# A change to a kernel

A Trainium2 kernel in Tile for eight cores. Each change is traced through the code before it is run; then its result is given, and at the end why.

## The inputs

From the reference program:

~~~python
kernel_name = 'mk_vit_tower_d1_tok_img2048_r4_c12fca'
~~~

The reference program's inputs, by name, type and shape, before any split over the cores:

~~~text
x: bfloat16 [8, 256, 64, 2]
L0_tok_log_dt: bfloat16 [256]
L0_tok_B_ri: bfloat16 [256, 64, 2]
L0_tok_inv_A_real: bfloat16 [256, 64]
L0_tok_A_imag: bfloat16 [256, 64]
L0_attn_w_in: bfloat16 [2048, 512]
L0_attn_w_param: bfloat16 [2064, 512]
L0_attn_w_out: bfloat16 [512, 1024]
L0_ffn_Wr: bfloat16 [32, 512]
L0_ffn_br: bfloat16 [32]
L0_ffn_W1: bfloat16 [32, 256, 512]
L0_ffn_W2: bfloat16 [32, 512, 256]
L0_ffn_Ws1: bfloat16 [512, 512]
L0_ffn_Ws2: bfloat16 [512, 512]
~~~

## The kernel

This version passes the check below.

~~~python
import concourse.bass as bass
import concourse.tile as tile
from concourse import mybir
from concourse.masks import make_identity
from concourse.kernels.custom_comms.mesh import tile_mesh_allgather_device, tile_mesh_alltoall_device
BF = mybir.dt.bfloat16
F32 = mybir.dt.float32
AF = mybir.ActivationFunctionType
ALU = mybir.AluOpType
GROUPS = [list(range(8))]
CORES = ("core_a", "core_b", "hbm")
CT_ = 128
def input_shard_spec():
    return {
        "x": (None, CORES, None, None),
        "L0_tok_log_dt": (CORES,),
        "L0_tok_B_ri": (CORES, None, None),
        "L0_tok_inv_A_real": (CORES, None),
        "L0_tok_A_imag": (CORES, None),
        "L0_ffn_W1": (CORES, None, None),
        "L0_ffn_W2": (CORES, None, None),
    }
def kernel(tc, ins, outs):
    nc = tc.nc
    out = outs[0]
    V, G, S, T = nc.vector, nc.gpsimd, nc.scalar, nc.tensor
    S.preload_act_table_set("natural_log_exp_and_others")
    from contextlib import ExitStack
    with ExitStack() as es:
        cst = es.enter_context(tc.sbuf_pool(name="cst", bufs=1))
        wts = es.enter_context(tc.sbuf_pool(name="wts", bufs=1))
        act = es.enter_context(tc.sbuf_pool(name="act", bufs=1))
        lp = es.enter_context(tc.sbuf_pool(name="lp", bufs=1))
        xgp = es.enter_context(tc.sbuf_pool(name="xgp", bufs=2))
        drp = es.enter_context(tc.tile_pool(name="drp", bufs=2, space=bass.MemoryType.DRAM))
        eatt = ExitStack()
        atw = eatt.enter_context(tc.sbuf_pool(name="atw", bufs=1))
        cx = act.tile([128, 2, 128], BF, name="cx")
        nar = act.tile([16, 2, 64], BF, name="nar")
        nai = act.tile([16, 2, 64], BF, name="nai")
        nb = act.tile([16, 2, 64, 2], BF, name="nb")
        ldt = act.tile([128, 16], BF, name="ldt")
        brb = cst.tile([128, 32], BF, name="brb")
        for a in range(2):
            nc.sync.dma_start(cx[:, a, :], ins["x"][:, a * 16:(a + 1) * 16].rearrange("c h n r -> c h (n r)"))
        nc.gpsimd.dma_start(nai[:], ins["L0_tok_A_imag"].rearrange("(a h) n -> h a n", a=2))
        nc.scalar.dma_start(nar[:], ins["L0_tok_inv_A_real"].rearrange("(a h) n -> h a n", a=2))
        nc.scalar.dma_start(nb[:], ins["L0_tok_B_ri"].rearrange("(a h) n r -> h a n r", a=2))
        for a in range(2):
            nc.gpsimd.dma_start(ldt[a * 64:(a + 1) * 64, :],
                                ins["L0_tok_log_dt"][a * 16:(a + 1) * 16].unsqueeze(0).to_broadcast([64, 16]))
        nc.scalar.dma_start(brb[:], ins["L0_ffn_br"][:].unsqueeze(0).to_broadcast([128, 32]))
        w_inT = atw.tile([128, 4, 2048], BF, name="w_inT")
        wbc = atw.tile([128, 4, 2, 1024], BF, name="wbc")
        wdt = atw.tile([128, 4, 16], BF, name="wdt")
        w_outT = atw.tile([128, 8, 512], BF, name="w_outT")
        wrT = wts.tile([128, 4, 32], BF, name="wrT")
        w1T = wts.tile([128, 4, 1024], BF, name="w1T")
        w2T = wts.tile([128, 2, 2048], BF, name="w2T")
        ws1T = wts.tile([128, 4, 512], BF, name="ws1T")
        ws2T = wts.tile([128, 4, 512], BF, name="ws2T")
        ident = cst.tile([128, 128], BF, name="ident")
        make_identity(nc, ident[:])
        identf = cst.tile([16, 16], F32, name="identf")
        V.tensor_copy(identf[:], ident[:16, :16])
        epsb = cst.tile([128, 1], F32, name="epsb")
        V.memset(epsb[:], 1.0e-5)
        onesd = cst.tile([128, 128], BF, name="onesd")
        V.memset(onesd[:], 1.0 / 512.0)
        selS = cst.tile([72, 8], BF, name="selS")
        V.memset(selS[:], 0.0)
        for k in range(3):
            V.tensor_copy(selS[32 * k:32 * k + 8, :], ident[32 * k:32 * k + 8, 32 * k:32 * k + 8])
        cmask = cst.tile([128, 2, 64], BF, name="cmask")
        V.memset(cmask[:], 0.0)
        for par in range(2):
            rows = slice(64 * par, 64 * par + 64)
            G.affine_select(out=cmask[rows], in_=cmask[rows], pattern=[[1, 2], [2, 64]], compare_op=ALU.is_ge,
                            fill=1.0e30, base=-par, channel_multiplier=-2)
        hT = act.tile([128, 8, 4, 32], BF, name="hT")
        PE, PL = mybir.EngineType.PE, mybir.EngineType.Pool
        with tc.sbuf_pool(name="tk", bufs=1) as tk, tc.psum_pool(name="tkp", bufs=1) as tkp, \
                tc.manual_schedule(engines={PL}):
            w_parT = tk.tile([128, 4, 2064], BF, name="w_parT")
            nc.sync.dma_start_transpose(w_parT[:], ins["L0_attn_w_param"][:, :])
            nc.sync.dma_start_transpose(w_inT[:], ins["L0_attn_w_in"][:, :])
            nc.sync.dma_start_transpose(w_outT[:], ins["L0_attn_w_out"][:, :])
            pT = tkp.tile([128, 320], BF, name="pT")
            for i, src in enumerate((nar[:].rearrange("h a n -> h (a n)"), nai[:].rearrange("h a n -> h (a n)"),
                                     nb[:, :, :, 0].rearrange("h a n -> h (a n)"),
                                     nb[:, :, :, 1].rearrange("h a n -> h (a n)"))):
                T.transpose(pT[:, i * 16:(i + 1) * 16], src, ident[:16, :16])
            cxv = cx[:].rearrange("p a (n r) -> p (a n) r", r=2)
            for r in range(2):
                T.transpose(pT[:, 64 + 128 * r:192 + 128 * r], cxv[:, :, r], ident[:])
            prm = tk.tile([128, 4, 16], F32, name="prm")
            V.tensor_copy(prm[:].rearrange("p a h -> p (a h)"), pT[:, 0:64])
            dt = tk.tile([128, 16], F32, name="dt")
            ex = tk.tile([128, 16], F32, name="ex")
            S.activation(dt[:], ldt[:], AF.Exp)
            S.activation(ex[:], prm[:, 0, :], AF.Exp)
            cc = tk.tile([128, 2, 8, 16], BF, name="cc")
            cn = tk.tile([128, 2, 8, 16], BF, name="cn")
            S.copy(cc[:, 0].rearrange("p c h -> p (c h)"), pT[:, 64:192])
            S.mul(cc[:, 1].rearrange("p c h -> p (c h)"), pT[:, 192:320], -1.0)
            S.mul(cn[:, 0].rearrange("p c h -> p (c h)"), pT[:, 192:320], -1.0)
            S.mul(cn[:, 1].rearrange("p c h -> p (c h)"), pT[:, 64:192], -1.0)
            def t16(n):
                return tk.tile([128, 16], F32, name=n)
            u, v, u2, v2, p_, pp, den, rr, q_ = (t16(n) for n in ("u", "v", "u2", "v2", "p_", "pp", "den", "rr", "q_"))
            stt = V.scalar_tensor_tensor
            stt(u[:], ex[:], -0.5, dt[:], op0=ALU.mult, op1=ALU.mult)
            stt(v[:], prm[:, 1, :], 0.5, dt[:], op0=ALU.mult, op1=ALU.mult)
            V.tensor_mul(v2[:], v[:], v[:])
            V.tensor_scalar(p_[:], u[:], -1.0, 1.0, op0=ALU.mult, op1=ALU.add)
            V.tensor_mul(pp[:], p_[:], p_[:])
            V.tensor_add(den[:], pp[:], v2[:])
            V.reciprocal(rr[:], den[:])
            V.tensor_mul(u2[:], u[:], u[:])
            V.tensor_add(q_[:], u2[:], v2[:])
            V.tensor_scalar(q_[:], q_[:], -1.0, 1.0, op0=ALU.mult, op1=ALU.add)
            DP = [tk.tile([128, 2, 16], F32, name="dp%d" % k) for k in range(9)]
            V.tensor_mul(DP[0][:, 0, :], q_[:], rr[:])
            stt(DP[0][:, 1, :], v[:], 2.0, rr[:], op0=ALU.mult, op1=ALU.mult)
            for k in range(1, 9):
                sq = tk.tile([128, 2, 16], F32, name="sq%d" % k)
                P = DP[k - 1]
                V.tensor_mul(sq[:], P[:], P[:])
                stt(DP[k][:, 1, :], P[:, 0, :], 2.0, P[:, 1, :], op0=ALU.mult, op1=ALU.mult)
                V.tensor_sub(DP[k][:, 0, :], sq[:, 0, :], sq[:, 1, :])
            sw, psw, vsw, ga, gb_ = (t16(n) for n in ("sw", "psw", "vsw", "ga", "gb_"))
            GP = tk.tile([128, 2, 4, 16], F32, name="GP")
            stt(sw[:], dt[:], 2.0, rr[:], op0=ALU.mult, op1=ALU.mult)
            G.tensor_mul(psw[:], p_[:], sw[:])
            G.tensor_mul(vsw[:], v[:], sw[:])
            G.tensor_mul(ga[:], prm[:, 2, :], psw[:])
            G.tensor_mul(gb_[:], prm[:, 3, :], vsw[:])
            G.tensor_sub(GP[:, 0, 0, :], ga[:], gb_[:])
            G.tensor_mul(ga[:], prm[:, 2, :], vsw[:])
            G.tensor_mul(gb_[:], prm[:, 3, :], psw[:])
            G.tensor_add(GP[:, 1, 0, :], ga[:], gb_[:])
            QF = tk.tile([128, 2, 16, 16], F32, name="QF")
            QB = tk.tile([128, 2, 128, 16], BF, name="QB")
            V.memset(QF[:, 0, 0, :], 1.0)
            V.memset(QF[:, 1, 0, :], 0.0)
            for k in range(7):
                m = 1 << k
                big = m >= 32
                Q, dty = (QB, BF) if big else (QF, F32)
                if big:
                    d = tk.tile([128, 2, 16], BF, name="db%d" % k)
                    V.tensor_copy(d[:], DP[k][:])
                else:
                    d = DP[k]
                if m == 16:
                    V.tensor_copy(QB[:, :, 0:16, :], QF[:])
                out_ = QF if m < 16 else QB
                t1 = tk.tile([128, 2, m, 16], dty, name="qa%d" % k)
                t2 = tk.tile([128, 2, m, 16], dty, name="qb%d" % k)
                dre = d[:, 0, :].unsqueeze(1).unsqueeze(1).to_broadcast([128, 2, m, 16])
                dim = d[:, 1, :].unsqueeze(1).to_broadcast([128, m, 16])
                V.tensor_mul(t1[:], Q[:, :, 0:m, :], dre)
                V.tensor_mul(t2[:, 0, :, :], Q[:, 1, 0:m, :], dim)
                V.tensor_mul(t2[:, 1, :, :], Q[:, 0, 0:m, :], dim)
                V.tensor_sub(out_[:, 0, m:2 * m, :], t1[:, 0], t2[:, 0])
                V.tensor_add(out_[:, 1, m:2 * m, :], t1[:, 1], t2[:, 1])
            for i in range(2):
                m = 1 << i
                d = DP[7 + i]
                g1 = tk.tile([128, 2, m, 16], F32, name="g1%d" % i)
                g2 = tk.tile([128, 2, m, 16], F32, name="g2%d" % i)
                G.tensor_mul(g1[:], GP[:, :, 0:m, :], d[:, 0, :].unsqueeze(1).unsqueeze(1).to_broadcast([128, 2, m, 16]))
                G.tensor_mul(g2[:, 0], GP[:, 1, 0:m, :], d[:, 1, :].unsqueeze(1).to_broadcast([128, m, 16]))
                G.tensor_mul(g2[:, 1], GP[:, 0, 0:m, :], d[:, 1, :].unsqueeze(1).to_broadcast([128, m, 16]))
                G.tensor_sub(GP[:, 0, m:2 * m, :], g1[:, 0], g2[:, 0])
                G.tensor_add(GP[:, 1, m:2 * m, :], g1[:, 1], g2[:, 1])
            GN = tk.tile([128, 2, 4, 16], BF, name="GN")
            G.tensor_copy(GN[:], GP[:])
            CP = tk.tile([128, 2, 4, 8, 16], BF, name="CP")
            c1 = tk.tile([128, 2, 4, 8, 16], BF, name="c1")
            c2 = tk.tile([128, 2, 4, 8, 16], BF, name="c2")
            for r in range(2):
                G.tensor_mul(c1[:, r], GN[:, 0].unsqueeze(2).to_broadcast([128, 4, 8, 16]),
                             cc[:, r].unsqueeze(1).to_broadcast([128, 4, 8, 16]))
                G.tensor_mul(c2[:, r], GN[:, 1].unsqueeze(2).to_broadcast([128, 4, 8, 16]),
                             cn[:, r].unsqueeze(1).to_broadcast([128, 4, 8, 16]))
            G.tensor_add(CP[:], c1[:], c2[:])
            for k in range(4):
                wv = w_parT[:, k, :].rearrange("p (h j) -> p h j", j=129)
                for b in range(2):
                    S.copy(wbc[:, k, b, :].rearrange("p (h d) -> p h d", d=64), wv[:, :, 1 + 64 * b:65 + 64 * b])
                S.copy(wdt[:, k, :], wv[:, :, 0])
            send1 = tk.tile([128, 8, 4, 32], BF, name="send1")
            pks = [tkp.tile([128, 16, 4, 8], F32, name="pk%d" % hh) for hh in range(2)]
            for h in range(16):
                for r in range(2):
                    for hh in range(2):
                        rows = slice(hh * 64, hh * 64 + 64)
                        T.matmul(pks[hh][:, h, :, :], QB[rows, r, :, h], CP[rows, r, :, :, h], start=(r == 0), stop=(r == 1))
            for hh in range(2):
                (V.tensor_copy if hh == 0 else S.copy)(
                    send1[:, :, :, hh * 16:(hh + 1) * 16].rearrange("p c a h -> p c a h"),
                    pks[hh][:].rearrange("p h a c -> p c a h"))
            tile_mesh_alltoall_device(tc, hT[:].rearrange("p r a h -> p r (a h)"),
                                      send1[:].rearrange("p c a h -> p c (a h)"), replica_groups=GROUPS)
        nc.sync.dma_start_transpose(wrT[:], ins["L0_ffn_Wr"][:, :])
        nc.sync.dma_start_transpose(ws1T[:], ins["L0_ffn_Ws1"][:, :])
        nc.sync.dma_start_transpose(w1T[:], ins["L0_ffn_W1"].rearrange("e m d -> (e m) d"))
        nc.sync.dma_start_transpose(w2T[:], ins["L0_ffn_W2"].rearrange("e d m -> (e d) m"))
        nc.sync.dma_start_transpose(ws2T[:], ins["L0_ffn_Ws2"][:, :])
        h2b = act.tile([128, 4, 256], BF, name="h2b")
        hs = act.tile([128, 4, 256], BF, name="hs")
        xs = act.tile([128, 2, 4 * CT_], BF, name="xs")
        zero = act.tile([8, 256], F32, name="zero")
        V.memset(zero[:], 0.0)
        ps_ = es.enter_context(tc.psum_pool(name="psm", bufs=1))
        psa = es.enter_context(tc.psum_pool(name="psa", bufs=2))
        at = eatt.enter_context(tc.sbuf_pool(name="at", bufs=2))
        atl = eatt.enter_context(tc.sbuf_pool(name="atl", bufs=4))
        def pt_a(shape, dt=F32, i=0):
            return ps_.tile(shape, dt, name="pa%d" % i, tag="pa%d" % i)
        def pt_b(shape, dt=F32):
            return psa.tile(shape, dt, name="pb", tag="pb")
        def pt_c(i, shape, dt=F32):
            return ps_.tile(shape, dt, name="pc%d" % i, tag="pc%d" % i)
        st_ = [dict() for _ in range(2)]
        def ln1(ch):
            d_ = st_[ch]
            hv = d_["hv"] = hT[:, 4 * ch:4 * ch + 4, :, :].rearrange("p r a h -> p a r h")
            st = pt_c(ch, [128, 2, 128])
            cen = at.tile([128, 4, 128], F32, name="cen1")
            sq = at.tile([128, 4, 128], BF, name="sqr1")
            rstd = at.tile([128, 128], F32, name="rstd1")
            for a in range(4):
                T.matmul(st[:, 0, :], onesd[:], hv[:, a], start=(a == 0), stop=(a == 3))
            for a in range(4):
                V.tensor_tensor(cen[:, a, :].rearrange("p (r h) -> p r h", r=4), hv[:, a],
                                st[:, 0, :].rearrange("p (r h) -> p r h", r=4), op=ALU.subtract)
            S.activation(sq[:], cen[:], AF.Square)
            yield
            for a in range(4):
                T.matmul(st[:, 1, :], onesd[:], sq[:, a, :], start=(a == 0), stop=(a == 3))
            S.activation(rstd[:], st[:, 1, :], AF.Ln, bias=epsb[:])
            S.activation(rstd[:], rstd[:], AF.Exp, scale=-0.5)
            xn1 = d_["xn1"] = at.tile([128, 4, 128], BF, name="xn1")
            V.tensor_mul(xn1[:], cen[:], rstd[:].unsqueeze(1).to_broadcast([128, 4, 128]))
            yield
            pd = pt_c(2 + ch, [128, 16])
            for k in range(4):
                T.matmul(pd[:], xn1[:, k, :], wdt[:, k, :], start=(k == 0), stop=(k == 3))
            ab = at.tile([128, 16], F32, name="ab")
            sp = at.tile([128, 16], F32, name="sp")
            spz = d_["spz"] = at.tile([8, 256], F32, name="spz")
            S.activation(ab[:], pd[:], AF.Abs)
            S.activation(ab[:], ab[:], AF.Exp, scale=-1.0)
            S.activation(ab[:], ab[:], AF.Ln, bias=1.0)
            V.scalar_tensor_tensor(sp[:], pd[:], 0.0, ab[:], op0=ALU.max, op1=ALU.add)
            nc.gpsimd.dma_start(spz[:].rearrange("z (t h) -> z t h", h=16), sp[:])
        def proj(ch):
            d_ = st_[ch]
            xn1 = d_["xn1"]
            XT = at.tile([128, 128, 8], BF, name="XT")
            BT = d_["BT"] = at.tile([128, 128, 8], BF, name="BT")
            CT = d_["CT"] = at.tile([128, 128, 8], BF, name="CT")
            CS = d_["CS"] = at.tile([128, 128, 8], BF, name="CS")
            SR = d_["SR"] = at.tile([128, 128, 8], BF, name="SR")
            Xp = d_["Xp"] = at.tile([128, 16, 64], BF, name="Xp")
            dst_ = {"x": XT, "r": SR, "b": BT, "c": CT}
            turn = -1
            for nm, g in (("r", 0), ("b", 0), ("r", 1), ("b", 1), ("c", 0), ("c", 1), ("x", 0), ("x", 1)):
                dst = dst_[nm]
                if True:
                    turn += 1
                    if ch == 0 and turn % 4 >= 2:
                        pp = pt_b([128, 4, 128])
                    else:
                        pp = pt_a([128, 4, 128], i=turn % 2)
                    for q in range(4):
                        o = (4 * g + q) * 128
                        for k in range(4):
                            if nm == "x":
                                w = w_inT[:, k, o:o + 128]
                            elif nm == "r":
                                w = w_inT[:, k, 1024 + o:1152 + o]
                            else:
                                w = wbc[:, k, 0 if nm == "b" else 1, o:o + 128]
                            T.matmul(pp[:, q, :], w, xn1[:, k, :], start=(k == 0), stop=(k == 3))
                    dv = dst[:, :, 4 * g:4 * g + 4].rearrange("p t h -> p h t")
                    if nm == "r":
                        e1 = at.tile([128, 4, 128], F32, name="e1")
                        S.activation(e1[:], pp[:], AF.Exp, scale=-1.0)
                        S.activation(e1[:], e1[:], AF.Ln, bias=1.0)
                        S.activation(e1[:], e1[:], AF.Exp, scale=-1.0)
                        V.tensor_tensor(dv, pp[:], e1[:], op=ALU.mult)
                    elif g == 0:
                        V.tensor_copy(dv, pp[:])
                    else:
                        S.copy(dv, pp[:])
                if (nm, g) == ("c", 1):
                    V.tensor_copy(CS[0:64], CT[64:128])
                    V.tensor_copy(CS[64:128], CT[0:64])
                yield
            XTf = XT[:].rearrange("p t h -> p (t h)")
            pxt = pt_c(3, [128, 16, 64], BF) if ch == 0 else pt_a([128, 16, 64], BF)
            for zt in range(16):
                for par in range(2):
                    rows = slice(64 * par, 64 * par + 64)
                    T.transpose(pxt[rows, zt, :], XTf[rows, zt * 64:(zt + 1) * 64], ident[rows, rows])
            V.tensor_copy(Xp[:], pxt[:])
        def decay(ch):
            d_ = st_[ch]
            spz = d_["spz"]
            Ss = at.tile([8, 256], F32, name="Ss")
            S3 = d_["S3"] = at.tile([72, 256], BF, name="S3")
            r1 = at.tile([8, 256], F32, name="r1")
            r2 = at.tile([8, 256], F32, name="r2")
            r1b = at.tile([8, 256], BF, name="r1b")
            Scol = d_["Scol"] = at.tile([128, 2, 8], F32, name="Scol")
            G.memset(S3[:], 0.0)
            V.tensor_tensor_scan(Ss[:], spz[:], zero[:], 0.0, op0=ALU.add, op1=ALU.add)
            V.tensor_copy(S3[0:8, :], Ss[:])
            V.tensor_sub(r1[:], Ss[:], S3[0:8, :])
            V.tensor_copy(S3[32:40, :], r1[:])
            V.tensor_copy(r1b[:], r1[:])
            V.tensor_sub(r2[:], r1[:], r1b[:])
            V.tensor_copy(S3[64:72, :], r2[:])
            psc = pt_c(2 + ch, [128, 2, 8])
            Sv = Ss[:].rearrange("z (j q par) -> z j q par", j=2, par=2)
            for j in range(2):
                for par in range(2):
                    T.matmul(psc[64 * par:64 * par + 64, j, :], Sv[:, j, :, par], identf[:8, :8], start=True, stop=True)
            V.tensor_copy(Scol[:], psc[:])
        def ssd(ch):
            d_ = st_[ch]
            BT, CT, CS, SR, Xp, S3, Scol = (d_[k] for k in ("BT", "CT", "CS", "SR", "Xp", "S3", "Scol"))
            S3v = S3[:].rearrange("z (j q par) -> z par j q", j=2, par=2)
            Bf, Cf, Csf = (t_[:].rearrange("p t h -> p (t h)") for t_ in (BT, CT, CS))
            yT = d_["yT"] = at.tile([128, 128, 8], BF, name="yT")
            yf = yT[:].rearrange("p t h -> p (t h)")
            srf = SR[:].rearrange("p t h -> p (t h)")
            py = [None, None]
            for zp in range(4):
                Ls, scs = [], []
                for z in (2 * zp, 2 * zp + 1):
                    pl = pt_b([128, 3, 2, 64])
                    sb = selS[:, z:z + 1].to_broadcast([72, 128])
                    for blk, j, diag in ((0, 0, True), (1, 1, False), (2, 1, True)):
                        T.matmul(pl[:, blk], sb, S3v[:, :, j, :], start=True, stop=not diag)
                        if diag:
                            T.matmul(pl[:, blk], ident[:], cmask[:], start=False, stop=True)
                    L = atl.tile([128, 3, 2, 64], BF, name="L")
                    S.activation(L[:, 0:2], pl[:, 0:2], AF.Exp, scale=-1.0, bias=Scol[:, 0, z:z + 1])
                    S.activation(L[:, 2], pl[:, 2], AF.Exp, scale=-1.0, bias=Scol[:, 1, z:z + 1])
                    Ls.append(L)
                yield
                for i, z in enumerate((2 * zp, 2 * zp + 1)):
                    sp_ = pt_c(i, [128, 3, 2, 64])
                    q = z * 128
                    for pi in range(2):
                        for pj in range(2):
                            rows = slice(64 * pj, 64 * pj + 64)
                            C_ = Cf if pi == pj else Csf
                            T.matmul(sp_[rows, 0:2, pi, :], Bf[rows, q:q + 64], C_[rows, q:q + 128], start=True, stop=True)
                        for pj in range(2):
                            rows = slice(64 * pj, 64 * pj + 64)
                            C_ = Cf if pi == pj else Csf
                            T.matmul(sp_[rows, 2, pi, :], Bf[rows, q + 64:q + 128], C_[rows, q + 64:q + 128],
                                     start=True, stop=True)
                    sc = atl.tile([128, 3, 2, 64], BF, name="sc")
                    V.tensor_mul(sc[:], sp_[:], Ls[i][:])
                    scs.append(sc)
                yield
                zq = zp // 2
                if zp % 2 == 0:
                    py[zq] = pt_c(2 + zq, [128, 4, 128])
                for i, z in enumerate((2 * zp, 2 * zp + 1)):
                    sc = scs[i]
                    for par in range(2):
                        o = py[zq][64 * par:64 * par + 64, z % 4, :]
                        T.matmul(o[:, 0:64], Xp[:, 2 * z, :], sc[:, 0, par, :], start=True, stop=True)
                        T.matmul(o[:, 64:128], Xp[:, 2 * z, :], sc[:, 1, par, :], start=True, stop=False)
                        T.matmul(o[:, 64:128], Xp[:, 2 * z + 1, :], sc[:, 2, par, :], start=False, stop=True)
                if zp % 2 == 1:
                    V.tensor_mul(yf[:, zq * 512:(zq + 1) * 512], py[zq][:].rearrange("p z i -> p (z i)"),
                                 srf[:, zq * 512:(zq + 1) * 512])
                yield
        def outproj(ch):
            d_ = st_[ch]
            yT = d_["yT"]
            tok = slice(ch * CT_, (ch + 1) * CT_)
            po = pt_a([128, 4, 128])
            for d in range(4):
                for f in range(8):
                    T.matmul(po[:, d, :], w_outT[:, f, d * 128:(d + 1) * 128], yT[:, :, f], start=(f == 0), stop=(f == 7))
            h2T = lp.tile([128, 4, 128], F32, name="h2T")
            for d in range(4):
                V.tensor_tensor(h2T[:, d, :].rearrange("p (r h) -> p r h", r=4), po[:, d, :].rearrange("p (r h) -> p r h", r=4),
                                d_["hv"][:, d], op=ALU.add)
            S.copy(h2b[:, :, tok], h2T[:])
            yield
            st = pt_a([128, 2, 128])
            cen2 = lp.tile([128, 4, 128], F32, name="cen2")
            sq2 = lp.tile([128, 4, 128], BF, name="sqr2")
            rstd2 = lp.tile([128, 128], F32, name="rstd2")
            for a in range(4):
                T.matmul(st[:, 0, :], onesd[:], h2b[:, a, tok], start=(a == 0), stop=(a == 3))
            V.tensor_tensor(cen2[:], h2T[:], st[:, 0, :].unsqueeze(1).to_broadcast([128, 4, 128]), op=ALU.subtract)
            S.activation(sq2[:], cen2[:], AF.Square)
            yield
            for a in range(4):
                T.matmul(st[:, 1, :], onesd[:], sq2[:, a, :], start=(a == 0), stop=(a == 3))
            S.activation(rstd2[:], st[:, 1, :], AF.Ln, bias=epsb[:])
            S.activation(rstd2[:], rstd2[:], AF.Exp, scale=-0.5)
            V.tensor_tensor(xs[:, ch, :].rearrange("p (a t) -> p a t", a=4), cen2[:],
                            rstd2[:].unsqueeze(1).to_broadcast([128, 4, 128]), op=ALU.mult)
            xgs.append(gather_tokens(ch))
        xgs, gbs = [], []
        def gather_tokens(ch):
            xg = xgp.tile([128, 8, 4 * CT_], BF, name="xg")
            tile_mesh_allgather_device(tc, xg[:], xs[:, ch, :], "R p f -> S p R f", replica_groups=GROUPS)
            return xg
        def router(ch):
            pr_ = pt_a([128, 32], i=1)
            for k in range(4):
                T.matmul(pr_[:], xs[:, ch, k * CT_:(k + 1) * CT_], wrT[:, k, :], start=(k == 0), stop=(k == 3))
            lg = lp.tile([128, 32], F32, name="lg")
            sg = lp.tile([128, 32], F32, name="sg")
            V.tensor_tensor(lg[:], pr_[:], brb[:], op=ALU.add)
            S.activation(lg[:], lg[:], AF.Exp, scale=-1.0)
            V.tensor_scalar_add(lg[:], lg[:], 1.0)
            V.reciprocal(sg[:], lg[:])
            sgp = sg[:].rearrange("p (g a b) -> p g a b", a=2, b=2)
            hi = lp.tile([128, 8, 2], F32, name="hi")
            lo = lp.tile([128, 8, 2], F32, name="lo")
            gw = lp.tile([128, 12], F32, name="gw")
            mk = lp.tile([128, 34], F32, name="mk")
            m1, m2, m3, v8, gm, w8 = (lp.tile([128, 8], F32, name=n) for n in ("m1", "m2", "m3", "v8", "gm", "w8"))
            gr = lp.tile([128, 12], F32, name="gr")
            er = lp.tile([128, 34], F32, name="er")
            wt = lp.tile([128, 32], F32, name="wt")
            ws = lp.tile([128, 1], F32, name="ws")
            gt_ = lp.tile([128, 32], BF, name="gt_")
            G.memset(gw[:], -7.0)
            G.memset(mk[:], -7.0)
            V.tensor_tensor(hi[:], sgp[:, :, :, 0], sgp[:, :, :, 1], op=ALU.max)
            V.tensor_tensor(lo[:], sgp[:, :, :, 0], sgp[:, :, :, 1], op=ALU.min)
            V.tensor_tensor(m1[:], hi[:, :, 0], hi[:, :, 1], op=ALU.max)
            V.tensor_tensor(m2[:], hi[:, :, 0], hi[:, :, 1], op=ALU.min)
            V.tensor_tensor(m3[:], lo[:, :, 0], lo[:, :, 1], op=ALU.max)
            V.tensor_tensor(m2[:], m2[:], m3[:], op=ALU.max)
            V.tensor_tensor(gw[:, 0:8], m1[:], m2[:], op=ALU.add)
            V.max(v8[:], gw[:])
            V.memset(v8[:, 4:8], -7.0)
            V.match_replace(gr[:], v8[:], gw[:], -3.0)
            V.tensor_single_scalar(gm[:], gr[:, 0:8], -2.0, op=ALU.is_lt)
            V.tensor_tensor(mk[:, 0:32].rearrange("p (g e) -> p g e", e=4), sg[:].rearrange("p (g e) -> p g e", e=4),
                            gm[:].unsqueeze(2).to_broadcast([128, 8, 4]), op=ALU.mult)
            V.max(w8[:], mk[:])
            V.memset(w8[:, 6:8], -7.0)
            V.match_replace(er[:], w8[:], mk[:], -3.0)
            V.scalar_tensor_tensor(wt[:], er[:, 0:32], -2.0, sg[:], op0=ALU.is_lt, op1=ALU.mult)
            V.reduce_sum(ws[:], wt[:], axis=mybir.AxisListType.X)
            V.tensor_scalar_add(ws[:], ws[:], 1.0e-20)
            V.reciprocal(ws[:], ws[:])
            V.tensor_scalar(gt_[:], wt[:], ws[:], 2.5, op0=ALU.mult, op1=ALU.mult)
            yield
            gs = lp.tile([4, 8, CT_], BF, name="gs")
            for r4 in range(2):
                pg = pt_a([4, 4, CT_], i=1)
                for r in range(4):
                    T.matmul(pg[:, r, :], gt_[:, 16 * r4 + 4 * r:16 * r4 + 4 * r + 4], ident[:], start=True, stop=True)
                V.tensor_copy(gs[:, 4 * r4:4 * r4 + 4, :], pg[:])
            gd = drp.tile([4, 8, CT_], BF, name="gd")
            tile_mesh_alltoall_device(tc, gd[:], gs[:], replica_groups=GROUPS)
            gb = [xgp.tile([128, 8, CT_], BF, name="gb%d" % e) for e in range(4)]
            for e in range(4):
                nc.sync.dma_start(gb[e][:].rearrange("p r t -> p (r t)"),
                                  gd[e].rearrange("r t -> (r t)").unsqueeze(0).to_broadcast([128, 8 * CT_]))
            gbs.append(gb)
        base = [lp.tile([CT_, 512], F32, name="base%d" % ch) for ch in range(2)]
        def shared_expert(ch):
            tok = slice(ch * CT_, (ch + 1) * CT_)
            for m in range(4):
                ps = pt_c(m % 2, [128, CT_]) if ch == 0 else pt_a([128, CT_], i=m % 2)
                for k in range(4):
                    T.matmul(ps[:], ws1T[:, k, m * 128:(m + 1) * 128], xs[:, ch, k * CT_:(k + 1) * CT_],
                             start=(k == 0), stop=(k == 3))
                rl = lp.tile([128, CT_], BF, name="rls%d" % m)
                S.activation(rl[:], ps[:], AF.Relu)
                V.tensor_mul(hs[:, m, tok], rl[:], rl[:])
            yield
            pf = pt_c(2, [CT_, 512]) if ch == 0 else pt_a([CT_, 512])
            for d in range(4):
                pfd = pf[:, d * 128:(d + 1) * 128]
                for m in range(4):
                    T.matmul(pfd, hs[:, m, tok], ws2T[:, m, d * 128:(d + 1) * 128], start=(m == 0), stop=False)
                T.matmul(pfd, h2b[:, d, tok], ident[:], start=False, stop=True)
            S.copy(base[ch][:], pf[:])
        def run(*gens):
            for g in gens:
                next(g, None)
        l0, l1, p0, p1, z0, z1, o0, o1, r0, r1, s0, s1 = (
            f(ch) for f in (ln1, proj, ssd, outproj, router, shared_expert) for ch in range(2))
        es.enter_context(tc.manual_schedule(engines={PE}))
        run(l0, l1, l0, l1, l0, p0, l1, p0, p0, p0, p0)
        decay(0)
        run(p0, p0, p0, z0, p1, p0)
        decay(1)
        run(z0, p1, z0, z0, p1, z0, p1, z0, z0, p1, z0, p1, z0, z0, p1, z0, p1, z0)
        run(z1, p1, z1, o0, z1, z1, o0, z1, z1, z1, o0, z1, z1, z1, r0, z1, z1)
        run(s0, o1, o1)
        eatt.close()
        hxp = es.enter_context(tc.sbuf_pool(name="hx", bufs=18))
        rlp = es.enter_context(tc.sbuf_pool(name="rlp", bufs=8))
        mo = es.enter_context(tc.sbuf_pool(name="mo", bufs=3))
        sn = es.enter_context(tc.sbuf_pool(name="sn", bufs=1))
        rls, hxs = {}, {}
        def unit(n):
            return n // 16, (n // 8) % 2, (n // 2) % 4, n % 2
        def up(n):
            ch, q, e, m = unit(n)
            ps = pt_b([128, 4, CT_])
            for k in range(4):
                T.matmul(ps[:], w1T[:, k, e * 256 + m * 128:e * 256 + (m + 1) * 128],
                         xgs[ch][:, 4 * q:4 * q + 4, k * CT_:(k + 1) * CT_], start=(k == 0), stop=(k == 3))
            rls[n] = rlp.tile([128, 4, CT_], BF, name="rl")
            S.activation(rls[n][:], ps[:], AF.Relu)
        def gate(n):
            ch, q, e, m = unit(n)
            rl = rls.pop(n)
            rg = mo.tile([128, 4, CT_], BF, name="rg")
            V.tensor_mul(rg[:], rl[:], gbs[ch][e][:, 4 * q:4 * q + 4, :])
            hxs[n] = hxp.tile([128, 4, CT_], BF, name="hx")
            V.tensor_mul(hxs[n][:], rg[:], rl[:])
        sd0 = sn.tile([CT_, 8, 512], BF, name="sd0")
        pos = {}
        def down(n):
            ch, q, e, m = unit(n)
            if n % 8 == 0:
                pos[q] = [pt_c(r, [CT_, 512]) for r in range(4)]
            for r in range(4):
                T.matmul(pos[q][r][:], hxs[n][:, r, :], w2T[:, m, e * 512:(e + 1) * 512],
                         start=(n % 8 == 0), stop=(n % 8 == 7))
            if n % 8 == 7:
                for r in range(4):
                    (V.tensor_copy if r % 2 == 0 else S.copy)(sd0[:, 4 * q + r, :], pos[q][r][:])
        def exchange(sd, w, i):
            rv = sn.tile([CT_, 8, w], BF, name="rv%d" % i)
            tile_mesh_alltoall_device(tc, rv[:], sd[:], replica_groups=GROUPS, stream="rv%d" % i)
            return rv
        def combine(ch, rv, c0, w, i):
            cols = slice(c0, c0 + w)
            s4 = sn.tile([CT_, 4, w], BF, name="s4_%d" % i)
            s2 = sn.tile([CT_, 2, w], BF, name="s2_%d" % i)
            s1 = sn.tile([CT_, w], F32, name="s1_%d" % i)
            fo = sn.tile([CT_, w], BF, name="fo%d" % i)
            V.tensor_tensor(s4[:], rv[:, 0:4, :], rv[:, 4:8, :], op=ALU.add)
            V.tensor_tensor(s2[:], s4[:, 0:2, :], s4[:, 2:4, :], op=ALU.add)
            V.tensor_tensor(s1[:], s2[:, 0, :], s2[:, 1, :], op=ALU.add)
            V.tensor_tensor(fo[:], s1[:], base[ch][:, cols], op=ALU.add)
            fg = sn.tile([CT_, 8, w], BF, name="fg%d" % i)
            tile_mesh_allgather_device(tc, fg[:], fo[:], "R p f -> S p R f", replica_groups=GROUPS, stream="fg%d" % i)
            nc.sync.dma_start(out[:, ch * CT_:(ch + 1) * CT_, cols].rearrange("c t d -> t c d"), fg[:])
        up(0)
        run(r0)
        up(1)
        run(o1)
        for n in (2, 3):
            up(n)
        run(r1, s0)
        for n in (4, 5, 6):
            up(n)
            gate(n - 4)
        down(0)
        up(7)
        gate(3)
        down(1)
        for n in (4, 5, 6):
            gate(n)
            if n == 4:
                run(s1)
            down(n - 2)
            up(n + 4)
        run(r1)
        for n in range(7, 24):
            gate(n)
            if n == 8:
                run(s1)
            if n < 20:
                up(n + 4)
            if n - 2 < 16:
                down(n - 2)
            if n == 17:
                rv0 = exchange(sd0, 512, 0)
        for n in range(24, 32):
            up(n)
            gate(n)
            if n == 26:
                combine(0, rv0, 0, 512, 0)
        last = None
        for i, (c0, w) in enumerate(((0, 256), (256, 128), (384, 128))):
            sd = sn.tile([CT_, 8, w], BF, name="sdh%d" % i)
            for r in range(8):
                po = pt_c(r % 4, [CT_, w])
                for n in range(8):
                    e, m = n // 2, n % 2
                    T.matmul(po[:], hxs[16 + 8 * (r // 4) + n][:, r % 4, :], w2T[:, m, e * 512 + c0:e * 512 + c0 + w],
                             start=(n == 0), stop=(n == 7))
                S.copy(sd[:, r, :], po[:])
            rv = exchange(sd, w, 1 + i)
            if last:
                combine(*last)
            last = (1, rv, c0, w, 1 + i)
        combine(*last)
~~~

## The check

Each version is built for the chip and then run in the instruction-level simulator with its race detector on. The run must end, and the outputs must be finite and agree with the reference within bounds. A version can fail by a data race, a semaphore race, a deadlock, NaN or inf, wrong values, a read of memory that it has not written, or a refusal by the build. The simulator fills memory that was never written with NaN and refuses most reads of bytes that still belong to an earlier tile. Tile gives a tile its slot at its first write; tiles of one tag take their slots in the order in which the code first writes them, while other ready work may be reordered; a deadlock over slots is found when the kernel is built.

## Change 1, to the kernel above

~~~diff
--- before.py
+++ after.py
@@ -33,6 +33,7 @@
         lp = es.enter_context(tc.sbuf_pool(name="lp", bufs=1))
         xgp = es.enter_context(tc.sbuf_pool(name="xgp", bufs=2))
         drp = es.enter_context(tc.tile_pool(name="drp", bufs=2, space=bass.MemoryType.DRAM))
+        rlp = es.enter_context(tc.sbuf_pool(name="rlp", bufs=8))
         eatt = ExitStack()
         atw = eatt.enter_context(tc.sbuf_pool(name="atw", bufs=1))
         cx = act.tile([128, 2, 128], BF, name="cx")
@@ -372,7 +373,7 @@
                 yield
                 zq = zp // 2
                 if zp % 2 == 0:
-                    py[zq] = pt_c(2 + zq, [128, 4, 128])
+                    py[zq] = pt_c(2 + (zq if ch == 0 else 0), [128, 4, 128])
                 for i, z in enumerate((2 * zp, 2 * zp + 1)):
                     sc = scs[i]
                     for par in range(2):
@@ -398,7 +399,7 @@
                                 d_["hv"][:, d], op=ALU.add)
             S.copy(h2b[:, :, tok], h2T[:])
             yield
-            st = pt_a([128, 2, 128])
+            st = pt_c(3, [128, 2, 128]) if ch == 0 else pt_a([128, 2, 128])
             cen2 = lp.tile([128, 4, 128], F32, name="cen2")
             sq2 = lp.tile([128, 4, 128], BF, name="sqr2")
             rstd2 = lp.tile([128, 128], F32, name="rstd2")
@@ -499,6 +500,17 @@
         def run(*gens):
             for g in gens:
                 next(g, None)
+        rls, hxs = {}, {}
+        def unit(n):
+            return n // 16, (n // 8) % 2, (n // 2) % 4, n % 2
+        def up(n, bank=None):
+            ch, q, e, m = unit(n)
+            ps = pt_b([128, 4, CT_]) if bank is None else pt_c(bank, [128, 4, CT_])
+            for k in range(4):
+                T.matmul(ps[:], w1T[:, k, e * 256 + m * 128:e * 256 + (m + 1) * 128],
+                         xgs[ch][:, 4 * q:4 * q + 4, k * CT_:(k + 1) * CT_], start=(k == 0), stop=(k == 3))
+            rls[n] = rlp.tile([128, 4, CT_], BF, name="rl")
+            S.activation(rls[n][:], ps[:], AF.Relu)
         l0, l1, p0, p1, z0, z1, o0, o1, r0, r1, s0, s1 = (
             f(ch) for f in (ln1, proj, ssd, outproj, router, shared_expert) for ch in range(2))
         es.enter_context(tc.manual_schedule(engines={PE}))
@@ -506,25 +518,28 @@
         decay(0)
         run(p0, p0, p0, z0, p1, p0)
         decay(1)
-        run(z0, p1, z0, z0, p1, z0, p1, z0, z0, p1, z0, p1, z0, z0, p1, z0, p1, z0)
-        run(z1, p1, z1, o0, z1, z1, o0, z1, z1, z1, o0, z1, z1, z1, r0, z1, z1)
-        run(s0, o1, o1)
+        run(z0, p1, z0, z0, p1, z0, z0, z0, p1, z0, z0, z0, p1, p1, o0, p1, o0, p1, p1, o0, z1, p1, z1)
+        run(r0, z1, z1)
+        up(0, 3)
+        run(z1)
+        up(1, 3)
+        run(z1, z1)
+        up(2, 3)
+        run(z1, r0)
+        up(3, 3)
+        run(z1, z1)
+        up(4, 3)
+        run(z1)
+        up(5, 3)
+        run(z1)
+        up(6, 3)
+        run(s0, o1)
+        up(7, 3)
+        run(o1)
         eatt.close()
         hxp = es.enter_context(tc.sbuf_pool(name="hx", bufs=18))
-        rlp = es.enter_context(tc.sbuf_pool(name="rlp", bufs=8))
         mo = es.enter_context(tc.sbuf_pool(name="mo", bufs=3))
         sn = es.enter_context(tc.sbuf_pool(name="sn", bufs=1))
-        rls, hxs = {}, {}
-        def unit(n):
-            return n // 16, (n // 8) % 2, (n // 2) % 4, n % 2
-        def up(n):
-            ch, q, e, m = unit(n)
-            ps = pt_b([128, 4, CT_])
-            for k in range(4):
-                T.matmul(ps[:], w1T[:, k, e * 256 + m * 128:e * 256 + (m + 1) * 128],
-                         xgs[ch][:, 4 * q:4 * q + 4, k * CT_:(k + 1) * CT_], start=(k == 0), stop=(k == 3))
-            rls[n] = rlp.tile([128, 4, CT_], BF, name="rl")
-            S.activation(rls[n][:], ps[:], AF.Relu)
         def gate(n):
             ch, q, e, m = unit(n)
             rl = rls.pop(n)
@@ -561,39 +576,30 @@
             fg = sn.tile([CT_, 8, w], BF, name="fg%d" % i)
             tile_mesh_allgather_device(tc, fg[:], fo[:], "R p f -> S p R f", replica_groups=GROUPS, stream="fg%d" % i)
             nc.sync.dma_start(out[:, ch * CT_:(ch + 1) * CT_, cols].rearrange("c t d -> t c d"), fg[:])
-        up(0)
-        run(r0)
-        up(1)
+        run(s0)
+        for n in range(4):
+            gate(n)
+        down(0)
         run(o1)
-        for n in (2, 3):
-            up(n)
-        run(r1, s0)
-        for n in (4, 5, 6):
-            up(n)
-            gate(n - 4)
-        down(0)
-        up(7)
-        gate(3)
         down(1)
+        run(r1)
+        up(8)
+        up(9)
         for n in (4, 5, 6):
             gate(n)
-            if n == 4:
+            down(n - 2)
+            up(n + 6)
+        run(s1, r1)
+        for n in range(7, 26):
+            gate(n)
+            if n == 10:
                 run(s1)
-            down(n - 2)
-            up(n + 4)
-        run(r1)
-        for n in range(7, 24):
-            gate(n)
-            if n == 8:
-                run(s1)
-            if n < 20:
-                up(n + 4)
+            up(n + 6)
             if n - 2 < 16:
                 down(n - 2)
             if n == 17:
                 rv0 = exchange(sd0, 512, 0)
-        for n in range(24, 32):
-            up(n)
+        for n in range(26, 32):
             gate(n)
             if n == 26:
                 combine(0, rv0, 0, 512, 0)
~~~

### Trace

1. Hunks in order.
 - Pool `rlp` (bufs=8) is opened before `eatt`; its later opening is removed.
 - `py[zq] = pt_c(2 + (zq if ch == 0 else 0), ...)`: chunk 1 now keeps both halves on tag pc2.
 - `st = pt_c(3, ...) if ch == 0 else pt_a(...)`: chunk 0's second norm uses pc3.
 - `rls`, `hxs`, `unit` and `up` move earlier, and `up` gains `bank`.
 - The run lists of z0, p1, o0, z1, r0, s0 and o1 are rewritten, with `up(0..7, 3)` interleaved.
 - The tail is rewritten: gates 0 to 3, a different placement of o1, r1, s0 and s1, and lookahead `up(n + 6)`.

2. `rlp` space. One `rl` is 4*128*2 = 1024 B, and eight are 8 KiB. While `at` is open, the approximate sizes are atw 40 KiB, at 51, atl 6, wts 24, act 11, lp 15, xgp 32, cst 1 and rlp 8. That is near 188 KiB against about 208 usable. With `tk` open in place of `at`, the sum is of similar order. Opening it before `eatt` also keeps the pools nested when `eatt.close()` runs. Space raises no fault.

3. Does chunk 1 on pc2 alone hold both `py` halves safely? `py[0]` is allocated in the third z1 step (zp=0) and read by `V.tensor_mul(yf[:, 0:512], ...)` in the sixth (zp=1). `py[1]` is allocated in the ninth (zp=2). The first tile's last reader precedes the second's first write, so one slot is enough. This frees pc3 for `up(n, 3)`.

4. How many steps does each generator need?
 - `ln1` has 2 yields, so three nexts.
 - `proj` has 8 yields, so nine nexts.
 - `outproj` has 2 yields, so three nexts; `router` and `shared_expert` have 1 each, so two.
 - `ssd` has three yields per `zp` and four trips. Next 1 makes the zp=0 L tiles, next 2 its scores, next 3 its `py`. Next 10 makes the zp=3 L tiles, next 11 its scores, and next 12 its `py` followed by `V.tensor_mul(yf[:, 512:1024], ...)`.

5. Count z0 in the new order. `run(p0, p0, p0, z0, p1, p0)` gives one. In `run(z0, p1, z0, z0, p1, z0, z0, z0, p1, z0, z0, z0, p1, p1, o0, ...)` the groups are 1 + 2 + 3 + 3 = 9. The total is 10. The old long list had 1+2+1+2+1+2+1+1 = 11, plus the same early one, which is 12.

6. Does any later line advance z0? The lists that follow name r0, z1, s0, o1, r1 and s1 only. `run` calls `next(g, None)` once per name and never drains a generator. So z0 stops at the yield after the zp=3 L tiles. Nexts 11 and 12 never happen: the scores for z = 6, 7, their `py` matmuls and the multiply into the second half of `yf` are never issued.

7. What is then in chunk 0's `yT`? It is `at.tile([128, 128, 8], BF)`, flattened as (t h), 1024 columns. The only writer of columns 0 to 511 is the zp=1 multiply (next 6), which ran. Columns 512 to 1023, which are t = 64 to 127, have the zp=3 multiply as their only writer, and that is absent. No memset covers them.

8. Who reads those columns? In o0's first step, `T.matmul(po[:, d, :], w_outT[:, f, ...], yT[:, :, f], ...)` takes all 128 t for every f from 0 to 7. The first instruction, d=0 and f=0, already streams t = 64 to 127, which nothing wrote. `yT` has a slot from the zp=1 write, so the build has a tile to address and program dependencies are satisfied. The `at` pool opens after `tk` closed, so those bytes may have belonged to an earlier tile or may never have been written; either way the read is of bytes this tile did not write.

9. Count the others.
 - p1 gets 1 + 9 = 10 for nine needed; the tenth returns None harmlessly.
 - z1 gets 2 + 2 + 1 + 2 + 1 + 2 + 1 + 1 = 12, complete before `run(s0, o1)`.
 - o0 gets three before r0, so `xgs[0]` exists before `up(0, 3)`.
 - o1 gets three, the last in the tail before `r1`; r0, r1, s0 and s1 get two each.
 Only z0 is short.

10. Does the PE order block on a slot before the read? z0's ninth next writes a zp=2 `py[1]` on pc3 that no one reads; its accessors are only matmuls, so it is released after them. `st` on pc3 in o0's second step follows it in PE order. `po` takes pa0 between p1 turn 5 (pa1) and turn 6 (pa0), and its readers are VectorE adds that need nothing later on TensorE. The unread L tiles of zp=3 are released after their activations, and atl has four buffers. No cycle appears.

11. `up(0..7, 3)` reuse pc3 one at a time, each released by its Relu into one of eight `rl` slots. Nothing needs a ninth slot until `up(8)`, after gates 0 to 3. At n=7 in the tail, `up(13)` leaves units 8 to 13 live, six slots. For n=10, `up(16)` reads `xgs[1]`, appended by then. The last trip, n=25, issues `up(31)`, so every unit is covered once.

12. `hx` has 18 slots: at n=17 units 16 and 17 are live beside the last chunk-0 ones awaiting `down(15)`, and the final stage holds 16. `down(0)` takes pc0 to pc3 after s0's second step used pc2 and after `up(7)` released pc3. These close.

13. Weighing: the missing z0 steps are certain on every schedule, because the omission is in Python trace order. The first consequence is o0's matmul reading the unwritten half of chunk 0's `yT`. NaN downstream is the alternative look of the same fault if the bytes were never used and the read is allowed; tokens 64 to 127 of the (r h) order would carry it through the norm and gather. No other fault was found. The forecast is a failure by reading memory that was not written, with NaN as second choice.

Verdict before the run: it reads memory that it has not written, or goes out of bounds (chance of passing: 3 in 100).

### Result

The version read memory that it had not written, or went out of bounds.

~~~text
concourse.bass_interp.WorkerFailure: Worker process crashed during simulation: 1 (exit code 1), 2 (exit code 1), 3 (exit code 1), 4 (exit code 1), 5 (exit code 1), 6 (exit code 1), 7 (exit code 1), 8 (exit code 1)
Worker 1 raised RuntimeError: Attempt to read data for sbuf tensor yT_721 (id: 127) accessed memory that's potentially conflicting with
- qb6_326 (line 160, id: 83)
(The other workers' errors are in this exception's `raised`, and on stderr.)
~~~

## Trying a fix

Steps 5 to 8 already found this fault: `yT_721` is chunk 0's `yT`, whose columns 512 to 1023 are read by o0 after only ten of twelve z0 nexts. Their bytes earlier belonged to `qb6_326`, the `tk` tile from `name="qb%d" % k`. Both missing z0 nexts must precede the first o0.

~~~diff
--- before.py
+++ after.py
@@ -519,5 +519,5 @@
         run(p0, p0, p0, z0, p1, p0)
         decay(1)
-        run(z0, p1, z0, z0, p1, z0, z0, z0, p1, z0, z0, z0, p1, p1, o0, p1, o0, p1, p1, o0, z1, p1, z1)
+        run(z0, p1, z0, z0, p1, z0, z0, z0, p1, z0, z0, z0, p1, z0, p1, z0, o0, p1, o0, p1, p1, o0, z1, p1, z1)
         run(r0, z1, z1)
         up(0, 3)
~~~

z0 now gets 1 + 11 = 12 nexts, so the zp=3 multiply fills the second half of `yf` before o0. The chunk 0 `py[1]` on pc3 is then read before `st` takes pc3. The added steps need two more `sc` tiles from a tag of four and allocate no new pool. z1, o1, the routers and the tail keep their counts. The remaining risk is a slot or collective ordering fault that the early crash hid. Chance of passing: 91 in 100.

The patched version passed the check.

The pass confirms that twelve z0 advances before `o0` cure the fault, and that the build finds no slot deadlock with them; the patched version was not run on a chip. The patch issues missing work and adds no order beyond it. Nothing of the change is given up. The surplus tenth `p1` remains and does nothing.

## Why change 1 failed

The rule that decides the case is in the kernel's own code: `run` calls `next(g, None)` once per name and never drains a generator, so work after the last advance is never issued. The check adds that most reads of bytes which still belong to an earlier tile are refused. Before the change, 1 + 11 = 12 advances of z0 stood before the first `o0`, so the zp=3 multiply into the second half of `yf` was issued; the change left ten, and it was not.

On a chip (not run) the code settles that half of chunk 0's `yT` would hold another tile's bytes and feed `outproj`, so its results would be wrong; this is not only a checker's objection.

The trace in hindsight. The forecast was right. Steps 4 to 6 decided it, and step 8 followed the shortfall to the first `outproj` matmul. The result settles step 8's open alternative: the bytes belonged to an earlier tile and were not fresh memory. It also settles step 13's second choice of NaN, since the read was refused before any value spread. Step 2 did not sum the space for the time `tk` is open, but the version built and ran. Steps 9 to 12 looked for another fault and found none; the pass of the patched version bears that out for the simulator, with the unread `py[1]` tile of step 10 now completed and read.

To carry over. When run lists that step Python generators are rewritten, count the `next` calls each generator gets before its consumer and compare them with its yields, plus one where code follows the last yield, since that code needs a `next` of its own; a runner that uses `next(g, None)` hides both shortfall and surplus.
